# A change to a kernel

A Trainium2 kernel in raw Bass. Each change is traced through the code before it is run; then its result is given, and at the end why.

## The reference

~~~python
import numpy as np
import jax
import jax.numpy as jnp
def _softmax(x, axis=-1):
    return jax.nn.softmax(x, axis=axis)
def _gelu(x):
    return jax.nn.gelu(x, approximate=True)
def _silu(x):
    return jax.nn.silu(x)
def _sigmoid(x):
    return jax.nn.sigmoid(x)
def _layernorm(x, axis=-1, eps=1e-05):
    m = jnp.mean(x, axis=axis, keepdims=True)
    v = jnp.var(x, axis=axis, keepdims=True)
    return (x - m) / jnp.sqrt(v + eps)
def _scatter_add(tgt, idx, src, axis=0):
    return tgt.at[idx].add(src)
def _segment_sum(src, seg, n):
    return jax.ops.segment_sum(src, seg, n)
kernel_name = 'mk_conv_preact_d2_conv_nchw256_r4_98800e'
def setup_inputs(seed: int=0):
    np.random.seed(seed)
    _w = jnp.asarray
    def _rec_inputs():
        import jax
        import jax.numpy as jnp
        _gk = jax.random.key(seed)
        x = -8.268e-05 + 0.9999 * jax.random.normal(jax.random.fold_in(_gk, 1), (16, 64, 56, 56), jnp.float32)
        return x
    x = _rec_inputs()
    def _L0_conv_setup():
        import jax, jax.numpy as jnp
        import numpy as np
        B, C, H, W = (16, 64, 56, 56)
        HEADS, DH, WS = (16, 16, 7)
        EPS = 1e-06
        key = jax.random.key(seed)
        k1, k2, k3 = jax.random.split(key, 3)
        return {'x': jax.random.normal(k1, (B, C, H, W), jnp.float32), 'bn_gamma': jnp.ones((C,), jnp.float32), 'bn_beta': jnp.zeros((C,), jnp.float32), 'bn_mean': jnp.zeros((C,), jnp.float32), 'bn_var': jnp.ones((C,), jnp.float32), 'qk_w': jax.random.normal(k2, (2 * C, C), jnp.float32) * 0.02, 'v_w': jax.random.normal(k3, (C, C), jnp.float32) * 0.02}
    _L0_conv_all = _L0_conv_setup()
    _L0_conv_in = {k: v for k, v in _L0_conv_all.items() if k in ('bn_gamma', 'bn_beta', 'bn_mean', 'bn_var', 'qk_w', 'v_w')}
    del _L0_conv_all
    def _L1_conv_setup():
        import jax, jax.numpy as jnp
        import numpy as np
        KSIZE = 5
        PAD = 2
        DILATE = 1
        STRIDE = 1
        NHEADS = 8
        def extract_patches(x, ksize=KSIZE, pad=PAD, dilate=DILATE, stride=STRIDE):
            N, D, H, W = x.shape
            xp = jnp.pad(x, ((0, 0), (0, 0), (pad, pad), (pad, pad)))
            Ho = (H + 2 * pad - dilate * (ksize - 1) - 1) // stride + 1
            Wo = (W + 2 * pad - dilate * (ksize - 1) - 1) // stride + 1
            slices = []
            for i in range(ksize):
                for j in range(ksize):
                    r0, c0 = (i * dilate, j * dilate)
                    slices.append(xp[:, :, r0:r0 + (Ho - 1) * stride + 1:stride, c0:c0 + (Wo - 1) * stride + 1:stride])
            return jnp.stack(slices, axis=2)
        key = jax.random.key(seed)
        k1, k2 = jax.random.split(key)
        N, D, H, W = (8, 64, 56, 56)
        outC = 64
        x = jax.random.normal(k1, (N, D, H, W), dtype=jnp.float32)
        w_out = jax.random.normal(k2, (outC, D), dtype=jnp.float32) * (1.0 / np.sqrt(D))
        b_out = jnp.zeros((outC,), dtype=jnp.float32)
        return {'x': x, 'w_out': w_out, 'b_out': b_out}
    _L1_conv_all = _L1_conv_setup()
    _L1_conv_in = {k: v for k, v in _L1_conv_all.items() if k in ('w_out', 'b_out')}
    del _L1_conv_all
    return {'x': x, 'L0_conv_bn_gamma': _L0_conv_in['bn_gamma'], 'L0_conv_bn_beta': _L0_conv_in['bn_beta'], 'L0_conv_bn_mean': _L0_conv_in['bn_mean'], 'L0_conv_bn_var': _L0_conv_in['bn_var'], 'L0_conv_qk_w': _L0_conv_in['qk_w'], 'L0_conv_v_w': _L0_conv_in['v_w'], 'L1_conv_w_out': _L1_conv_in['w_out'], 'L1_conv_b_out': _L1_conv_in['b_out']}
def reference(x, L0_conv_bn_gamma, L0_conv_bn_beta, L0_conv_bn_mean, L0_conv_bn_var, L0_conv_qk_w, L0_conv_v_w, L1_conv_w_out, L1_conv_b_out):
    import jax
    import jax.numpy as jnp
    def _L0_conv_ref(x, bn_gamma, bn_beta, bn_mean, bn_var, qk_w, v_w):
        import jax, jax.numpy as jnp
        import numpy as np
        B, C, H, W = (16, 64, 56, 56)
        HEADS, DH, WS = (16, 16, 7)
        EPS = 1e-06
        Bb, Cc, Hh, Ww = x.shape
        scale = DH ** (-0.5)
        inv = bn_gamma / jnp.sqrt(bn_var + EPS)
        xn = (x - bn_mean[:, None, None]) * inv[:, None, None] + bn_beta[:, None, None]
        n1, n2 = (Hh // WS, Ww // WS)
        t = xn.reshape(Bb, Cc, WS, n1, WS, n2).transpose(0, 3, 5, 2, 4, 1)
        tok = t.reshape(Bb * n1 * n2, WS * WS, Cc)
        qk = (tok @ qk_w.T).reshape(-1, WS * WS, 2, HEADS, DH)
        q = qk[:, :, 0].transpose(0, 2, 1, 3)
        k = qk[:, :, 1].transpose(0, 2, 1, 3)
        attn = jax.nn.softmax(jnp.einsum('bhqd,bhkd->bhqk', q, k) * scale, axis=-1)
        v = jax.nn.relu(tok @ v_w.T).reshape(-1, WS * WS, HEADS, DH).transpose(0, 2, 1, 3)
        o = jnp.einsum('bhqk,bhkd->bhqd', attn, v)
        o = o.transpose(0, 2, 1, 3).reshape(Bb, n1, n2, WS, WS, Cc)
        out = o.transpose(0, 5, 3, 1, 4, 2).reshape(Bb, Cc, Hh, Ww)
        return out
    def _L1_conv_ref(x, w_out, b_out):
        import jax, jax.numpy as jnp
        import numpy as np
        KSIZE = 5
        PAD = 2
        DILATE = 1
        STRIDE = 1
        NHEADS = 8
        def extract_patches(x, ksize=KSIZE, pad=PAD, dilate=DILATE, stride=STRIDE):
            N, D, H, W = x.shape
            xp = jnp.pad(x, ((0, 0), (0, 0), (pad, pad), (pad, pad)))
            Ho = (H + 2 * pad - dilate * (ksize - 1) - 1) // stride + 1
            Wo = (W + 2 * pad - dilate * (ksize - 1) - 1) // stride + 1
            slices = []
            for i in range(ksize):
                for j in range(ksize):
                    r0, c0 = (i * dilate, j * dilate)
                    slices.append(xp[:, :, r0:r0 + (Ho - 1) * stride + 1:stride, c0:c0 + (Wo - 1) * stride + 1:stride])
            return jnp.stack(slices, axis=2)
        N, D, H, W = x.shape
        K2 = KSIZE * KSIZE
        hdim = D // NHEADS
        patches = extract_patches(x)
        p = patches.reshape(N, NHEADS, hdim, K2, H, W)
        q = x.reshape(N, NHEADS, hdim, 1, H, W)
        scores = (p * q).sum(axis=2, keepdims=True)
        att = jax.nn.softmax(scores, axis=3)
        out = (p * att).sum(axis=3).reshape(N, D, H, W)
        out = jnp.einsum('ndhw,od->nohw', out, w_out) + b_out[None, :, None, None]
        return out
    def _gn(v, G=32, eps=1e-05):
        B_, C_, H_, W_ = v.shape
        g = v.reshape(B_, G, C_ // G, H_, W_)
        m = jnp.mean(g, axis=(2, 3, 4), keepdims=True)
        s = jnp.var(g, axis=(2, 3, 4), keepdims=True)
        return ((g - m) / jnp.sqrt(s + eps)).reshape(v.shape)
    def _ln_c(v, eps=1e-06):
        m = jnp.mean(v, axis=1, keepdims=True)
        s = jnp.var(v, axis=1, keepdims=True)
        return (v - m) / jnp.sqrt(s + eps)
    def _ln_t(v, eps=1e-05):
        m = jnp.mean(v, axis=-1, keepdims=True)
        s = jnp.var(v, axis=-1, keepdims=True)
        return (v - m) / jnp.sqrt(s + eps)
    def _to_tokens(v):
        B_, C_, H_, W_ = v.shape
        return v.reshape(B_, C_, H_ * W_).transpose(0, 2, 1)
    def _from_tokens(t, like):
        B_, C_, H_, W_ = like.shape
        return t.transpose(0, 2, 1).reshape(B_, C_, H_, W_)
    x = x + _L0_conv_ref(_gn(x), L0_conv_bn_gamma, L0_conv_bn_beta, L0_conv_bn_mean, L0_conv_bn_var, L0_conv_qk_w, L0_conv_v_w)
    x = x + _L1_conv_ref(_gn(x), L1_conv_w_out, L1_conv_b_out)
    return x
_drawn_inputs = setup_inputs
def setup_inputs(seed=0):
    import zlib
    import numpy as np
    out = dict(_drawn_inputs(seed))
    spreads = {'L0_conv_bn_gamma': (1.0, 0.6),
     'L0_conv_bn_beta': (0.0, 0.8),
     'L0_conv_bn_mean': (0.0, 0.8),
     'L0_conv_bn_var': (1.0, 0.6),
     'L1_conv_b_out': (0.0, 0.1)}
    factors = {'L0_conv_qk_w': 8.0, 'L0_conv_v_w': 3.025}
    for name, (base, spread) in spreads.items():
        noise = np.random.default_rng([zlib.crc32(name.encode()), seed]).standard_normal(out[name].shape)
        drawn = base * np.exp(spread * noise) if base else spread * noise
        out[name] = jnp.asarray(drawn.astype(out[name].dtype))
    for name, factor in factors.items():
        out[name] = (out[name] * factor).astype(out[name].dtype)
    return out
~~~

## The kernel

This version passes the check below. Parts that the changes do not touch are left out, as marked.

~~~python
from contextlib import ExitStack
import concourse.bass as bass
from concourse import mybir
F32 = mybir.dt.float32
ALU = mybir.AluOpType
ACT = mybir.ActivationFunctionType
AX_X = mybir.AxisListType.X
P = 128
B, C, H, W = 16, 64, 56, 56
HW = H * W
BP = B // 2
BANK = 512
WS = 7
NI = H // WS
S = WS * WS
SP = 64
ELT = 4 * S
UT = 2 * ELT
HEADS_R = 8
HEADS_T = HEADS_R // 2
UNITS = BP * NI
VW = 48
ATT_SCALE = 16 ** -0.5
# ... lines 24 to 31 left out
KS = 5
R = 2
RG = 8
GR = H // RG
HR = GR + 2 * R
WP = W + 2 * R
HALO = HR * WP
RAW = HR * W
PIX = GR * W
LH = 8
# ... lines 42 to 86 stand in the diff
    order = []
# ... lines 88 to 104 stand in the diff
V_ORDER = [step for step in VECTOR_ORDER if step[0] == "value"]
RING_AT = {step: n for n, step in enumerate(RING_ORDER)}
V_AT = {step: n for n, step in enumerate(V_ORDER)}
LOADS = [("s", 0, 0), ("s", 0, 1), ("v", 0, 0), ("v", 0, 1), ("s", 1, 0), ("s", 1, 1)]
for j in range(LH - 1):
    LOADS += [("v", j + 1, 0)] + [("s", j + 2, a) for a in range(2) if j + 2 < LH] + [("v", j + 1, 1)]
# ... lines 111 to 118 stand in the diff
    earlier = [m for m in range(n) if RAW_SLOT[m] == RAW_SLOT[n]]
    return earlier[-1] if earlier else None
def merge_orders():
    TIMES = {"max": 4.6, "sub": 2.25, "reciprocal": 2.65}
    engine_of, time_of, needs, lag_of = {}, {}, {}, {}
    todo = {"dve": list(VECTOR_ORDER), "pool": list(POOL_ORDER), "pe": [], "act": []}
    def add(eng, step, time, after, lag=0.1):
        engine_of[step], time_of[step], needs[step], lag_of[step] = eng, time, [a for a in after if a], lag
        if eng in ("pe", "act"):
            todo[eng].append(step)
    def last_of(j, half):
        return [s for s in V_ORDER + RING_ORDER if s[:3] == ("value", j, half)]
    for n, step in enumerate(RING_ORDER):
        kind, j = step[:2]
        freed = ("sum", RING_ORDER[n - S_RING]) if n >= S_RING else None
        if kind == "score":
            rows, cols = shape_of(step[2])
            columns = GROUPS * rows * cols
            after = [freed, ("pixels", "s", j, step[3], GROUPS + 1)]
# ... lines 138 to 187 stand in the diff
            steps = last_of(j, half)
            for s in steps:
                earlier = None
                if s in RING_AT and RING_AT[s] > 0:
                    earlier = ("sum", RING_ORDER[RING_AT[s] - 1])
                elif s in V_AT and V_AT[s]:
                    earlier = ("sum", V_ORDER[V_AT[s] - 1])
                add("pe", ("sum", s), 1.0, [s, before, earlier])
    for n, (kind, j, a) in enumerate(LOADS):
        for piece in range(GROUPS + 2):
# ... lines 198 to 201 left out
            also = [s for s in RING_ORDER if s[:3] == ("value", j - 1, a)][-1:] if kind == "v" else []
            add("act", ("pixels", kind, j, a, piece), 0.9 if piece < GROUPS else 0.7,
                [free, ("pixels", kind, j, a, piece - 1) if piece else None,
                 ("pixels",) + LOADS[free_raw(n)] + (GROUPS - 1,) if free_raw(n) is not None else None] + also,
# ... lines 206 to 212 stand in the diff
            for step in (steps[:1] if eng in ("dve", "pool") else steps):
                if any(a not in end for a in needs[step]):
                    continue
                ready = max([end[a] for a in needs[step]], default=0.0) + lag_of[step]
# ... lines 217 to 219 left out
        (start, _, _), eng, step = best
        todo[eng].remove(step)
        free[eng] = end[step] = start + time_of[step]
        orders[eng].append(step)
    sync = [(end[("pixels",) + LOADS[free_raw(n)] + (GROUPS - 1,)], ("load", n)) for n in range(SLOTS_AT_FIRST, len(LOADS))]
# ... lines 225 to 231 stand in the diff
    return orders
ORDERS = merge_orders()
def build(nc, x, bn_gamma, bn_beta, bn_mean, bn_var, qk_w, v_w, w_out, b_out, out):
    x1_flat = nc.dram_tensor("x1_dram", (1, 2 * C * BP * HW + 2 * R * W), F32).ap()
    x1_dram = x1_flat[0:1, R * W:R * W + 2 * C * BP * HW].rearrange("o (p bp n) -> p (o bp) n", p=2 * C, bp=BP)
    attn_dram = nc.dram_tensor("attn_dram", (2, C, BP, RG, PIX), F32).ap()
    x_rows = x.rearrange("(bp b2) c h w -> (b2 c) bp (h w)", b2=2)
    out_rows = out.rearrange("(bp b2) c h w -> (b2 c) bp (h w)", b2=2)
    attn_rows = attn_dram.rearrange("b2 c bp rg n -> (b2 c) bp (rg n)")
    with ExitStack() as ctx:
        def sem(name):
            return ctx.enter_context(nc.semaphore(name))
        consts = ctx.enter_context(nc.sbuf_tensor("consts", [P, 2400], F32))
        arena = ctx.enter_context(nc.sbuf_tensor("arena", [P, ROOM], F32))
        PS = ctx.enter_context(nc.psum_tensor("PS", [P, 8, BANK], F32))
# ... lines 247 to 251 left out
        def room(n):
            used[1] += n
            assert used[1] <= ROOM, used[1]
            return arena[:, used[1] - n:used[1]]
        ident = const(P)
# ... lines 257 to 277 left out
        no_rows = const(R * W)
        t_scale, t_bias, t_tmp = const(BP), const(BP), const(BP)
        fold = w_nat_all[:, PIX:PIX + GROUP]
        par_s = chunk_stats[:, 0:2 * 2 * LH * GROUPS].rearrange("p (n q g) -> p n q g", n=2, g=GROUPS)
        xs = room(BP * HW).rearrange("p (b n) -> p b n", b=BP)
# ... lines 283 to 294 left out
        raw = [room(CH * RAW) for _ in range(2)]
        xs_halves = room(2 * GROUPS * HALO).rearrange("p (a g h w) -> p a g h w", a=2, g=GROUPS, h=HR)
        sc = [room(NK * PIX).rearrange("p (k n) -> p k n", k=NK)]
        early_pairs = used[1] // HW
        ring = [room(TILE) for _ in range(S_RING)]
        xv = room(HD * HALO).rearrange("p (c h w) -> p c h w", c=HD, h=HR)
# ... lines 301 to 306 stand in the diff
        used[1] = 0
        x1_in = [room(HW) for _ in range(BP)]
        at_in = [room(HW) for _ in range(BP)]
        x_loaded = [sem(f"x_loaded{i}") for i in range(BP)]
# ... lines 311 to 340 left out
        added = sem("added")
        pair_ready = sem("pair_ready")
        sel_done = sem("sel_done")
        row_par_ready = sem("row_par_ready")
# ... lines 345 to 358 stand in the diff
        lsub_done = sem("lsub_done")
        lexp_done = sem("lexp_done")
        total_done = sem("total_done")
        lden_done = sem("lden_done")
# ... lines 363 to 369 left out
        o_stored = [sem(f"o_stored{half}") for half in range(2)]
# ... lines 371 to 376 left out
        def unit_pixels(u):
            off = (u // NI) * HW + (u % NI) * W
# ... lines 379 to 397 left out
        def await_ring_tile(eng, step):
            n = RING_AT[step]
            if n < 2 * S_TILES:
                eng.wait_ge(dve_score, n + 1)
            else:
                eng.wait_ge(pool_tile, n + 1 - 2 * S_TILES)
        def await_scores_made(eng, j, a):
            await_ring_tile(eng, ("score", j, S_TILES - 1, a))
        def await_half_made(eng, j, half):
            eng.wait_ge(v_made, 1 + max(n for n, step in enumerate(V_ORDER) if step[:3] == ("value", j, half)))
            if POOL_SHARE[j][half]:
                await_ring_tile(eng, ("value", j, half, POOL_SHARE[j][half][-1]))
        def await_half_summed(eng, j, half):
            eng.wait_ge(v_summed, 1 + max(n for n, step in enumerate(V_ORDER) if step[:3] == ("value", j, half)))
            if POOL_SHARE[j][half]:
                eng.wait_ge(ring_summed, 1 + RING_AT[("value", j, half, POOL_SHARE[j][half][-1])])
        def await_room_for_half(eng, j, half):
            if j:
                eng.wait_ge(o_stored[half], STORES * j)
# ... lines 417 to 428 stand in the diff
        def over_channels(weight):
            return weight.rearrange("p (h w) -> p h w", w=W).unsqueeze(1).to_broadcast([P, CH, GR, W])
        def by_channel(tile):
            return tile.rearrange("p (c h w) -> p c h w", c=CH, h=GR)
        @block.sync
        def _(sp):
            sp.dma_start(xs[:, 0, :], x_rows[:, 0, :]).then_inc(x_loaded[0], 16)
            sp.wait_ge(w_zeroed, 1)
            for b2 in range(2):
                rows = slice(b2 * C, (b2 + 1) * C)
                sp.dma_start(w_nat[b2][:, rows], qk_w).then_inc(par_loaded, 16)
                sp.dma_start(w_nat[2][rows, rows], v_w).then_inc(par_loaded, 16)
                sp.dma_start(w_nat[3][rows, rows], w_out).then_inc(par_loaded, 16)
                for n, v in enumerate((bn_gamma, bn_beta, bn_mean, bn_var, b_out)):
                    sp.dma_start(par[rows, n:n + 1], v.rearrange("(c o) -> c o", o=1)).then_inc(par_loaded, 16)
            for bp in range(1, BP):
                sp.dma_start(xs[:, bp, :], x_rows[:, bp, :]).then_inc(x_loaded[bp], 16)
            sp.wait_ge(no_rows_ready, 1)
            sp.dma_start(x1_flat[0:1, 0:R * W], no_rows[0:1, :]).then_inc(edges_stored, 16)
# ... lines 448 to 462 stand in the diff
                for b2 in range(2):
                    off = (b2 * C + j * HD + a * CH) * BP * HW
                    at = x1_flat[0:1, off:off + 1]
                    src = bass.AP(at.tensor, at.offset, [[PIX, C], [BP * HW, CH], [1, RAW]])
                    sp.dma_start(buf[b2 * C:(b2 + 1) * C], src).then_inc(raw_loaded[RAW_SLOT[n]], 16)
            def load(n):
                if n >= SLOTS_AT_FIRST:
                    sp.wait_ge(scaled[RAW_SLOT[n]], RAW_TURN[n])
                if LOADS[n][0] == "s":
                    for g in range(GROUPS):
                        load_for_scores(n, g)
                else:
                    load_for_values(n)
            def spread(j):
                sp.wait_ge(lden_done, j + 1)
                if j:
                    sp.wait_ge(out_scaled, 2 * j)
                for i in range(GROUPS):
                    for c in range(CH):
                        sp.dma_start(lden_of_rows[c * GROUP:(c + 1) * GROUP, i],
                                     lden[i * GROUP:(i + 1) * GROUP]).then_inc(lden_spread, 16)
            def store_half(j, half):
                if (j, half) == LATE:
                    sp.wait_ge(out_norm, 1)
                else:
# ... lines 488 to 515 stand in the diff
            def reload_x1(bp):
                sp.dma_start(x1_in[bp], x1_dram[:, bp, :]).then_inc(x1_reloaded[bp], 16)
            def reload_early():
                for a in range(2):
                    await_scores_made(sp, LH - 1, a)
                sp.wait_ge(total_done, LH - 1)
                sp.wait_ge(weight_placed, V_AT[V_ORDER[-1]] + 1 - sum(step[1] == LH - 1 for step in V_ORDER))
# ... lines 523 to 548 left out
        def _(pool):
# ... lines 550 to 599 left out
            def expand_keys(k, up):
                b2, e = k // 2, k % 2
# ... lines 602 to 616 left out
                        pool.wait_ge(s_done, 4 * u + k - 3)
                    expand_keys(k, up)
                    if k == 1 and not (isinstance(u, int) and u < 2):
                        add_residual(u - 2, up)
# ... lines 621 to 627 stand in the diff
                i = nc.gpsimd.memset(q[:, :, :, R + W:WP], 0.0)
            i.then_inc(pads_zeroed, 1)
            pool.wait_ge(pads_zeroed, 1)
            def room_in_ring(step):
                if RING_AT[step] >= S_RING:
                    pool.wait_ge(ring_summed, RING_AT[step] + 1 - S_RING)
            def score_product(step):
                _, j, t, a = step
# ... lines 636 to 638 left out
                tile, x_part, by = score_operands(step)
                nc.gpsimd.tensor_tensor(tile, x_part, by, ALU.mult).then_inc(pool_tile, 1)
            def value_product(step):
                _, j, half, k = step
                pool.wait_ge(xv_ready[half], j + 1)
# ... lines 644 to 651 stand in the diff
                nc.gpsimd.tensor_tensor(o_loc[half], o_loc[half], lden_of_rows, ALU.mult).then_inc(out_scaled, 1)
            for step in POOL_ORDER:
                if step[0] == "score":
                    score_product(step)
# ... lines 656 to 660 left out
        def _(act):
# ... lines 662 to 727 left out
            def normalise_pixels(kind, j, a, piece):
# ... lines 729 to 737 left out
                if piece < CH:
                    if kind == "s":
                        scale, bias = (par_s[:, m, 2 * j + a, piece:piece + 1] for m in range(2))
                    else:
                        chan = j * HD + a * CH + piece
                        scale, bias = (row_par[:, m * C + chan:m * C + chan + 1] for m in range(2))
                    i = nc.scalar.activation(dst[:, piece, :, R:R + W], buf[:, piece], ACT.Identity, bias=bias, scale=scale)
                    if piece == CH - 1:
                        i.then_inc(scaled[RAW_SLOT[n]], 1)
                    return
                end = piece - CH
                if end == 0:
                    act.wait_ge(scaled[RAW_SLOT[n]], RAW_TURN[n] + 1)
                h = (0, R + GR)[end]
                rows = dst[:, :, h:h + R, R:R + W]
# ... lines 753 to 780 stand in the diff
                v = sc[j % 2][:, m * KS:(m + 1) * KS, :].rearrange("p k n -> p (k n)")
                nc.scalar.activation(v, v, ACT.Exp).then_inc(lexp_done, 1)
            def place_weight(n):
                _, j, _, k = V_ORDER[n]
                if k % KS == 0 or n == 0 or V_ORDER[n - 1][2] != V_ORDER[n][2]:
                    act.wait_ge(lexp_done, SUB_PARTS * j + k // KS + 1)
                if n >= W_BANKS:
                    act.wait_ge(v_made, n + 1 - W_BANKS)
                nc.scalar.activation(PS[:, 2 + n % W_BANKS, 0:PIX], sc[j % 2][:, k, :], ACT.Copy).then_inc(weight_placed, 1)
            def evict_half(j, half):
                await_half_summed(act, j, half)
                await_room_for_half(act, j, half)
                nc.scalar.activation(o_loc[half], PS[:, 4:8, 0:PIX], ACT.Copy).then_inc(evicted, 1)
            for step in ORDERS["act"]:
                if step[0] == "pixels":
# ... lines 796 to 801 stand in the diff
                    place_weight(step[1])
                else:
                    evict_half(*step[1:])
        @block.vector
        def _(dve):
# ... lines 807 to 931 left out
            for g in range(GROUPS):
                for c in range(CH):
                    src = PS[g * GROUP:(g + 1) * GROUP, 2, 0:2 * C].rearrange("p (n q c) -> p n q c", n=2, c=CH)
# ... lines 935 to 938 left out
            def score_product(task):
                _, j, t, a = task
                if t == 0:
                    dve.wait_ge(xs_ready[a], 1)
                if RING_AT[task] >= S_RING:
                    dve.wait_ge(ring_summed, RING_AT[task] + 1 - S_RING)
                tile, x_part, by = score_operands(task)
# ... lines 946 to 952 stand in the diff
                                        AX_X, ALU.max).then_inc(lmax_done, 1)
            def subtract_part(j, m):
                if m == 0:
                    dve.wait_ge(lmax_done, MAX_PARTS * (j + 1))
# ... lines 957 to 959 left out
            def value_product(task):
                _, j, half, k = task
# ... lines 962 to 1001 left out
        def _(pe):
# ... lines 1003 to 1108 left out
            nc.tensor.transpose(PS[0:2 * BP, 1, 0:P], g_pair, ident).then_inc(sel_done, 1)
            pe.wait_ge(pair_ready, 2)
            for n in range(2):
                for b2 in range(2):
# ... lines 1113 to 1144 stand in the diff
                _, j, half, k = task
                if task in V_AT:
                    n = V_AT[task]
                    pe.wait_ge(v_made, n + 1)
                    tile = v_tiles[n % V_RING]
                else:
                    await_ring_tile(pe, task)
# ... lines 1152 to 1156 left out
                for i in range(GROUPS):
                    for c in range(CH):
                        src, dst = slice(i * GROUP, (i + 1) * GROUP), slice(c * GROUP, (c + 1) * GROUP)
                        mm = nc.tensor.matmul(PS[dst, 4 + i, 0:PIX], ident[src, src], tile[src, c * PIX:(c + 1) * PIX],
                                              start=done == 0, stop=done == NK - 1)
                mm.then_inc(v_summed if task in V_AT else ring_summed, 1)
            for step in ORDERS["pe"]:
                if step[0] == "total":
                    total(*step[1:])
# ... lines 1166 to 1173 stand in the diff
                    if bp:
                        pe.wait_ge(fin_ready, 2 * bp + g - 1)
                    for k in range(4 * g, 4 * g + 4):
                        i = nc.tensor.matmul(PS[:, k, 0:PIX], wout_T, at_in[bp][:, k * PIX:(k + 1) * PIX],
# ... lines 1178 to 1181 left out
def kernel(**inputs):
# ... lines 1183 to 1188 left out
    for name in _INS:
        a = _np.ascontiguousarray(inputs[name])
        arrays[f"in_{name}_dram"] = a
        args.append(nc.dram_tensor(f"in_{name}_dram", a.shape, _mybir.dt.from_np(a.dtype), kind="ExternalInput").ap())
    args.append(nc.dram_tensor("out_dram", (B, C, H, W), _mybir.dt.float32, kind="ExternalOutput").ap())
# ... lines 1194 to 1196 left out
~~~

## The check

Each version is built for the chip and then run in the instruction-level simulator with its race detector on. The run must end, and the outputs must be finite and agree with the reference within bounds. A version can fail by a data race, a semaphore race, a deadlock, NaN or inf, wrong values, a read of memory that it has not written, or a refusal by the build. The simulator fills memory that was never written with NaN and refuses most reads of bytes that still belong to an earlier tile.

## Change 1, to the kernel above

~~~diff
--- before.py
+++ after.py
@@ -42,45 +42,37 @@
 HD = C // LH
 NK = KS * KS
 CH = HD // 2
-TILE = CH * (GR + R) * (W + R)
-HALF_PLANE = [(0, 0), (0, 1), (0, 2)] + [(dy, dx) for dy in (1, 2) for dx in range(-2, 3)]
+TILE = CH * (GR + R) * W
+HALF_PLANE = [(dy, dx) for dy in (2, 1) for dx in range(-2, 3)] + [(0, 2), (0, 1), (0, 0)]
 ALL_SHIFTS = [(dy, dx) for dy in range(-2, 3) for dx in range(-2, 3)]
 def slot_of(dy, dx):
     return (dy + R) * KS + dx + R
-def region(dy, dx):
-    rows = GR + dy
-    c0 = min(R, R - dx)
-    return R - dy, rows, c0, W + abs(dx)
-def segments(rows, cols):
-    if rows * cols <= BANK:
-        return [(0, rows)]
-    half = (rows + 1) // 2
-    return [(0, half), (half, rows)]
+def mirrored_columns(dx):
+    return max(0, dx), max(0, -dx), W - abs(dx)
 S_TILES = len(HALF_PLANE)
-UNITS_OF = [(t, s) for t, (dy, dx) in enumerate(HALF_PLANE) for s in range(len(segments(*region(dy, dx)[1::2])))]
-S_UNITS = len(UNITS_OF)
 GROUPS = 4
 GROUP = P // GROUPS
-STORES = 16 * GROUPS * CH
+STORES = 16 * GROUPS
 ROOM = 50800
 SPREADS = 16 * GROUPS * GROUPS
 MAX_PARTS, SUB_PARTS = 4, KS
 S_RING, V_RING = 3, 3
 W_BANKS = 2
-RECIPROCAL_AT = 47
+RECIPROCAL_AT = 5
 SCALE_AT = [1, 3]
-SHARE_AT = [9, 17]
-POOL_SHARE = [[range(0), range(0)]] * (LH - 1) + [[range(16, NK), range(16, NK)]]
+SHARE_AT = 10
+POOL_SHARE = [[(16, 17), (21, 22)]] * (LH - 1) + [[range(18, NK), range(15, NK)]]
 LATE = (LH - 1, 1)
 def shape_of(t):
-    _, rows, _, cols = region(*HALF_PLANE[t])
-    return rows, cols
+    return GR + HALF_PLANE[t][0], W
+def t_dy(t):
+    return HALF_PLANE[t][0]
 def vector_order():
     order = [("score", 0, t, a) for t in range(S_TILES) for a in range(2)]
     for j in range(LH):
         order += [("max", j, m) for m in range(MAX_PARTS)] + [("sub", j, m) for m in range(SUB_PARTS)]
         own = [("value", j, half, k) for half in range(2) for k in range(NK) if k not in POOL_SHARE[j][half]]
-        at = RECIPROCAL_AT * len(own) // (2 * NK)
+        at = len(own) - RECIPROCAL_AT
         order += own[:at] + [("reciprocal", j)] + own[at:]
     return order + [("norm",) + LATE]
 def pool_order():
@@ -88,17 +80,17 @@
     for j in range(1, LH + 1):
         own = [[("value", j - 1, half, k) for k in POOL_SHARE[j - 1][half]] for half in range(2)]
         if j == LH:
-            order += own[0][:2] + [("scale", j - 2, 0), ("scale", j - 2, 1)] + own[0][2:] + own[1] + [("scale", LH - 1, 0)]
+            order += [("scale", j - 2, 0), ("scale", j - 2, 1)] + own[0] + own[1] + [("scale", LH - 1, 0)]
             break
         for n, (t, a) in enumerate((t, a) for t in range(S_TILES) for a in range(2)):
             if j > 1 and n in SCALE_AT:
                 order.append(("scale", j - 2, SCALE_AT.index(n)))
             order.append(("score", j, t, a))
-            for half in range(2):
-                if n >= SHARE_AT[half] and (n - SHARE_AT[half]) % 2 == 0:
-                    order += own[half][:1]
-                    own[half] = own[half][1:]
-        assert not own[0] and not own[1]
+            if n >= SHARE_AT and (n - SHARE_AT) % 2 == 0:
+                order += own[0][:1]
+                own[0] = own[0][1:]
+        order += own[1]
+        assert not own[0]
     return order
 VECTOR_ORDER, POOL_ORDER = vector_order(), pool_order()
 RING_ORDER = VECTOR_ORDER[:2 * S_TILES] + [step for step in POOL_ORDER if step[0] != "scale"]
@@ -111,8 +103,7 @@
 SLOTS_AT_FIRST = 4
 RAW_SLOT = [n if n < SLOTS_AT_FIRST else n % 2 for n in range(len(LOADS))]
 RAW_TURN = [RAW_SLOT[:n].count(slot) for n, slot in enumerate(RAW_SLOT)]
-EARLY_DMAS = 2 * GROUPS * CH
-LOAD_DMAS = [EARLY_DMAS if n == 0 else GROUPS * CH if kind == "s" else 2 for n, (kind, _, _) in enumerate(LOADS)]
+LOAD_DMAS = [GROUPS if kind == "s" else 2 for kind, _, _ in LOADS]
 def loaded_by(n):
     return 16 * sum(LOAD_DMAS[m] for m in range(n + 1) if RAW_SLOT[m] == RAW_SLOT[n])
 def free_raw(n):
@@ -138,50 +129,43 @@
             if n < 2 * S_TILES:
                 add("dve", step, 0.15 + 1.04e-3 * columns, after)
             else:
-                add("pool", step, 0.25 + 1.95e-3 * columns, after)
+                add("pool", step, 0.15 + (1.7 if t_dy(step[2]) == 0 else 2.2 if HALF_PLANE[step[2]][1] == 0 else 1.82) * 1e-3 * columns, after)
         else:
-            add("pool", step, 3.3, [freed, ("pixels", "v", j, step[2], CH + 1), ("exp", j, step[3] // KS)])
+            add("pool", step, 3.0, [freed, ("pixels", "v", j, step[2], CH + 1), ("exp", j, step[3] // KS)])
     for n, step in enumerate(V_ORDER):
-        add("dve", step, 1.8, [("sum", V_ORDER[n - V_RING]) if n >= V_RING else None, ("weight", n),
+        add("dve", step, 1.76, [("sum", V_ORDER[n - V_RING]) if n >= V_RING else None, ("weight", n),
                                ("pixels", "v", step[1], step[2], CH + 1)])
-        add("act", ("weight", n), 0.52, [("exp", step[1], step[3] // KS), V_ORDER[n - W_BANKS] if n >= W_BANKS else None])
+        add("act", ("weight", n), 0.48, [("exp", step[1], step[3] // KS), V_ORDER[n - W_BANKS] if n >= W_BANKS else None])
     for j in range(LH):
         for m in range(MAX_PARTS):
-            add("dve", ("max", j, m), TIMES["max"], [("copy", j, S_UNITS - 1)])
+            add("dve", ("max", j, m), TIMES["max"], [("copy", j, S_TILES - 1)])
         for m in range(SUB_PARTS):
             add("dve", ("sub", j, m), TIMES["sub"], [("max", j, MAX_PARTS - 1)])
             add("act", ("exp", j, m), 1.85, [("sub", j, m)])
-        add("dve", ("reciprocal", j), TIMES["reciprocal"], [("total", j, NK - 1)])
+        add("dve", ("reciprocal", j), TIMES["reciprocal"], [("total", j, SUB_PARTS - 1)])
         for half in range(2):
             summed = [("sum", s) for s in last_of(j, half)]
             if (j, half) == LATE:
                 add("dve", ("norm", j, half), 1.85, summed + [("reciprocal", j)], 3.0)
                 continue
             add("act", ("evict", j, half), 1.6, summed + [("scale", j - 1, half) if j else None], 0.1)
-            add("pool", ("scale", j, half), 3.4, [("evict", j, half), ("reciprocal", j)], 5.0)
-        for k in range(NK):
-            add("pe", ("total", j, k), 0.72, [("exp", j, k // KS), ("sub", j, SUB_PARTS - 1), ("total", j, k - 1) if k else None])
-        for u, (t, s) in enumerate(UNITS_OF):
+            add("pool", ("scale", j, half), 3.0, [("evict", j, half), ("reciprocal", j)], 5.0)
+        for m in range(SUB_PARTS):
+            add("pe", ("total", j, m), 3.4, [("exp", j, m), ("sub", j, SUB_PARTS - 1), ("total", j, m - 1) if m else None])
+        cleared = [("total", j - 2, SUB_PARTS - 1)] if j >= 2 else [("pixels", "v", 0, 1, CH + 1)]
+        if j >= 2:
+            cleared += [("weight", n) for n, v in enumerate(V_ORDER) if v[1] == j - 2][-1:]
+            cleared += [s for s in RING_ORDER if s[:2] == ("value", j - 2)][-1:]
+        add("act", ("borders", j), 1.0, cleared)
+        for t in range(S_TILES):
             rows, cols = shape_of(t)
-            lo, hi = segments(rows, cols)[s]
-            last = s == len(segments(rows, cols)) - 1
-            before = ("copy", j, u - 1) if u else ("copy", j - 1, S_UNITS - 1) if j else None
+            before = ("copy", j, t - 1) if t else ("copy", j - 1, S_TILES - 1) if j else None
             for a in range(2):
-                made = ("score", j, t, a)
-                here = ("sum", made) if last else ("part", made)
-                n = RING_AT[made]
-                earlier = ("sum", RING_ORDER[n - 1]) if n and not (a == 1 and not last) else None
-                if last and a == 0:
-                    earlier = ("part", ("score", j, t, 1)) if s else earlier
-                if a == 1 and not last:
-                    earlier = ("part", ("score", j, t, 0))
-                add("pe", here, 0.3 + 1.67e-3 * (hi - lo) * cols, [made, before, earlier], 1.0 if j else 0.1)
-            ends = ("sum", ("score", j, t, 1)) if last else ("part", ("score", j, t, 1))
-            copies = 1 if t == 0 else 2
-            add("act", ("copy", j, u), copies * (0.2 + 0.83e-3 * min(PIX, (hi - lo) * W)),
-                [ends] + ([("weight", n) for n, v in enumerate(V_ORDER) if v[1] == j - 2][-1:] if j >= 2 else [])
-                + ([("total", j - 2, NK - 1)] if j >= 2 else [("pixels", "v", 0, 1, GROUPS + 1)])
-                + ([s for s in RING_ORDER if s[:2] == ("value", j - 2)][-1:] if j >= 2 else []), 0.6 if j else 0.1)
+                n = RING_AT[("score", j, t, a)]
+                add("pe", ("sum", ("score", j, t, a)), 0.2 + 1.67e-3 * rows * cols,
+                    [("score", j, t, a), before, ("sum", RING_ORDER[n - 1]) if n else None], 0.6 if j else 0.1)
+            add("act", ("copy", j, t), (1 if HALF_PLANE[t] == (0, 0) else 2) * 0.5,
+                [("sum", ("score", j, t, 1)), ("borders", j)], 0.4 if j else 0.1)
     for j in range(LH):
         for half in range(2):
             before = ("evict", j, 0) if half else ("evict", j - 1, 1) if j else None
@@ -206,7 +190,7 @@
                 0.3 + (10.0 if free_raw(n) is not None and not piece else 0.0))
     end, free = {}, {eng: 0.0 for eng in todo}
     orders = {eng: [] for eng in todo}
-    rank = {"weight": 0, "exp": 1, "evict": 1, "sum": 0, "part": 1, "copy": 2, "total": 3, "pixels": 4}
+    rank = {"weight": 0, "exp": 1, "evict": 1, "sum": 0, "copy": 2, "total": 3, "borders": 3, "pixels": 4}
     while any(todo.values()):
         best = None
         for eng, steps in todo.items():
@@ -225,7 +209,7 @@
     sync += [(end[("reciprocal", j)], ("spread", j)) for j in range(LH)]
     sync += [(end[("norm", j, half) if (j, half) == LATE else ("scale", j, half)], ("store", j, half))
              for j in range(LH) for half in range(2)]
-    sync.append((max(end[("score", LH - 1, S_TILES - 1, 1)], end[("total", LH - 2, NK - 1)],
+    sync.append((max(end[("score", LH - 1, S_TILES - 1, 1)], end[("total", LH - 2, SUB_PARTS - 1)],
                      end[("weight", V_AT[("value", LH - 1, 0, 0)] - 1)], end[("pixels",) + LOADS[-1] + (GROUPS - 1,)]),
                  ("reload",)))
     orders["sp"] = [step for _, step in sorted(sync)]
@@ -301,6 +285,7 @@
         sc.append(room(NK * PIX).rearrange("p (k n) -> p k n", k=NK))
         raw += [sc[1].rearrange("p k n -> p (k n)")[:, n * CH * RAW:(n + 1) * CH * RAW] for n in range(2)]
         v_tiles = [room(CH * PIX) for _ in range(V_RING)]
+        room(2)
         lden_of_rows = room(GROUPS * PIX).rearrange("p (i n) -> p i n", i=GROUPS)
         o_loc = [room(CH * PIX).rearrange("p (c n) -> p c n", c=CH) for _ in range(2)]
         smax, lsum = PS[:, 1, 0:PIX], PS[:, 1, 0:PIX]
@@ -345,14 +330,13 @@
         no_rows_ready = sem("no_rows_ready")
         edges_stored = sem("edges_stored")
         pads_zeroed = sem("pads_zeroed")
-        x1_stored = sem("x1_stored")
+        x1_stored = [sem(f"x1_stored{late}") for late in range(2)]
         raw_loaded = [sem(f"raw_loaded{n}") for n in range(SLOTS_AT_FIRST)]
         scaled = [sem(f"scaled{n}") for n in range(SLOTS_AT_FIRST)]
         xs_ready = [sem(f"xs_ready{a}") for a in range(2)]
         xv_ready = [sem(f"xv_ready{a}") for a in range(2)]
         dve_score = sem("dve_score")
         pool_tile = sem("pool_tile")
-        part_summed = sem("part_summed")
         ring_summed = sem("ring_summed")
         sc_copied = sem("sc_copied")
         lmax_done = sem("lmax_done")
@@ -417,12 +401,13 @@
         def score_operands(step):
             _, j, t, a = step
             dy, dx = HALF_PLANE[t]
-            r0, rows, c0, cols = region(dy, dx)
+            r0, rows = R - dy, GR + dy
             X = xs_halves[:, a]
-            tile = ring[RING_AT[step] % S_RING][:, 0:GROUPS * rows * cols]
-            return (tile.rearrange("p (g h w) -> p g h w", g=GROUPS, h=rows),
-                    X[:, :, r0:r0 + rows, c0:c0 + cols],
-                    X[:, :, r0 + dy:r0 + dy + rows, c0 + dx:c0 + dx + cols])
+            tile = ring[RING_AT[step] % S_RING][:, 0:GROUPS * rows * W]
+            here, there = X[:, :, r0:r0 + rows, R:R + W], X[:, :, R:R + rows, R + dx:R + dx + W]
+            if dx == -1:
+                here, there = there, here
+            return tile.rearrange("p (g h w) -> p g h w", g=GROUPS, h=rows), here, there
         def shifted_values(half, k):
             dy, dx = ALL_SHIFTS[k]
             return xv[:, half * CH:(half + 1) * CH, R + dy:R + dy + GR, R + dx:R + dx + W]
@@ -448,15 +433,13 @@
             sp.dma_start(x1_flat[0:1, R * W + 2 * C * BP * HW:], no_rows[0:1, :]).then_inc(edges_stored, 16)
             def store_x1(bp):
                 sp.wait_ge(added, NI * (bp + 1))
-                sp.dma_start(x1_dram[:, bp, :], xs[:, bp, :]).then_inc(x1_stored, 16)
-            def load_for_scores(n, g, r0=0, r1=GROUP):
+                sp.dma_start(x1_dram[:, bp, :], xs[:, bp, :]).then_inc(x1_stored[bp > BP // 2], 16)
+            def load_for_scores(n, g):
                 _, j, a = LOADS[n]
-                for c in range(CH):
-                    off = ((g // 2 * C + j * HD + a * CH + c) * BP + BP // 2 * (g % 2)) * HW + r0 * PIX
-                    at = x1_flat[0:1, off:off + 1]
-                    src = bass.AP(at.tensor, at.offset, [[PIX, r1 - r0], [1, RAW]])
-                    sp.dma_start(raw[RAW_SLOT[n]][c * GROUP + r0:c * GROUP + r1, g * RAW:(g + 1) * RAW],
-                                 src).then_inc(raw_loaded[RAW_SLOT[n]], 16)
+                off = ((g // 2 * C + j * HD + a * CH) * BP + BP // 2 * (g % 2)) * HW
+                at = x1_flat[0:1, off:off + 1]
+                src = bass.AP(at.tensor, at.offset, [[BP * HW, CH], [PIX, GROUP], [1, RAW]])
+                sp.dma_start(raw[RAW_SLOT[n]][:, g * RAW:(g + 1) * RAW], src).then_inc(raw_loaded[RAW_SLOT[n]], 16)
             def load_for_values(n):
                 _, j, a = LOADS[n]
                 buf = raw[RAW_SLOT[n]].rearrange("p (c n) -> p c n", c=CH)
@@ -488,28 +471,22 @@
                     sp.wait_ge(out_scaled, 2 * j + half + 1)
                 for i in range(GROUPS):
                     b2, first = i * GROUP // C, i * GROUP % C
-                    for c in range(CH):
-                        dst = attn_dram[b2, j * HD + half * CH + c].rearrange("bp rg n -> (bp rg) n")
-                        sp.dma_start(dst[first:first + GROUP], o_loc[half][c * GROUP:(c + 1) * GROUP, i]).then_inc(o_stored[half], 16)
-            for bp in range(BP - 1):
+                    dst = attn_dram[b2, j * HD + half * CH:j * HD + half * CH + CH].rearrange("c bp rg n -> c (bp rg) n")
+                    sp.dma_start(dst[:, first:first + GROUP], o_loc[half][:, i]).then_inc(o_stored[half], 16)
+            for bp in range(BP // 2 + 1):
                 store_x1(bp)
             sp.wait_ge(edges_stored, 32)
-            sp.wait_ge(x1_stored, 16 * (BP - 1))
+            sp.wait_ge(x1_stored[0], 16 * (BP // 2 + 1))
             sp.wait_ge(x1_stats, 2 * NI)
-            missing = [(BP - 1) * RG % GROUP - 1 if g % 2 else 0 for g in range(GROUPS)]
-            for g in range(GROUPS):
-                if g % 2:
-                    load_for_scores(0, g, 0, missing[g])
-                else:
-                    load_for_scores(0, g, 1, GROUP)
-            store_x1(BP - 1)
-            sp.wait_ge(x1_stored, 16 * BP)
-            for g in range(GROUPS):
-                if g % 2:
-                    load_for_scores(0, g, missing[g], GROUP)
-                else:
-                    load_for_scores(0, g, 0, 1)
-            load(1)
+            for n in range(2):
+                for g in range(0, GROUPS, 2):
+                    load_for_scores(n, g)
+            for bp in range(BP // 2 + 1, BP):
+                store_x1(bp)
+            sp.wait_ge(x1_stored[1], 16 * (BP // 2 - 1))
+            for n in range(2):
+                for g in range(1, GROUPS, 2):
+                    load_for_scores(n, g)
             sp.wait_ge(x1_stats, UNITS)
             for n in range(2, SLOTS_AT_FIRST):
                 load(n)
@@ -621,7 +598,8 @@
             units(pool, unit, peel=2)
             add_residual(UNITS - 2, 0)
             add_residual(UNITS - 1, 1)
-            pool.wait_ge(x1_stored, 16 * BP)
+            pool.wait_ge(x1_stored[0], 16 * (BP // 2 + 1))
+            pool.wait_ge(x1_stored[1], 16 * (BP // 2 - 1))
             pool.wait_ge(x1_stats, UNITS)
             for q in (xs_halves.rearrange("p a g h w -> p (a g) h w"), xv):
                 nc.gpsimd.memset(q[:, :, :, 0:R], 0.0)
@@ -644,8 +622,10 @@
                 pool.wait_ge(lexp_done, SUB_PARTS * j + k // KS + 1)
                 room_in_ring(step)
                 tile = by_channel(ring[RING_AT[step] % S_RING][:, 0:CH * PIX])
-                nc.gpsimd.tensor_tensor(tile, shifted_values(half, k), over_channels(sc[j % 2][:, k, :]),
-                                        ALU.mult).then_inc(pool_tile, 1)
+                by = shifted_values(half, k), over_channels(sc[j % 2][:, k, :])
+                if ALL_SHIFTS[k][1] == -1:
+                    by = by[::-1]
+                nc.gpsimd.tensor_tensor(tile, *by, ALU.mult).then_inc(pool_tile, 1)
             def scale_half(j, half):
                 pool.wait_ge(evicted, 2 * j + half + 1)
                 pool.wait_ge(lden_spread, SPREADS * (j + 1))
@@ -753,28 +733,29 @@
                 i = nc.scalar.activation(rows, rows, ACT.Copy, scale=edge[:, end:end + 1])
                 if end == 1:
                     i.then_inc((xs_ready if kind == "s" else xv_ready)[a], 1)
-            def copy_scores(j, u):
-                t, s = UNITS_OF[u]
-                dy, dx = HALF_PLANE[t]
-                r0, rows, c0, cols = region(dy, dx)
-                segs = segments(rows, cols)
-                if s == len(segs) - 1:
-                    act.wait_ge(ring_summed, RING_AT[("score", j, t, 1)] + 1)
-                else:
-                    act.wait_ge(part_summed, j * (S_UNITS - S_TILES) + u - t + 1)
-                if u == 0 and j >= 2:
+            def clear_borders(j):
+                if j >= 2:
                     act.wait_ge(total_done, j - 1)
                     for half in range(2):
                         if POOL_SHARE[j - 2][half]:
                             await_ring_tile(act, ("value", j - 2, half, POOL_SHARE[j - 2][half][-1]))
-                a, b = segs[s]
-                src = PS[:, 0, 0:(b - a) * cols].rearrange("p (h w) -> p h w", w=cols)
-                for sy, sx, py, px in {(dy, dx, 0, 0), (-dy, -dx, -dy, -dx)}:
-                    top, left = R + py - r0, R + px - c0
-                    dst = sc[j % 2][:, slot_of(sy, sx), :].rearrange("p (h w) -> p h w", w=W)
-                    lo, hi = max(a, top), min(b, top + GR)
-                    if lo < hi:
-                        i = nc.scalar.activation(dst[:, lo - top:hi - top], src[:, lo - a:hi - a, left:left + W], ACT.Copy)
+                for dx in (-2, -1, 1, 2):
+                    slots = sorted(slot_of(-dy, -dx) for dy, x in HALF_PLANE if x == dx)
+                    n, width = len(slots), abs(dx)
+                    first = 0 if dx > 0 else W - width
+                    maps = sc[j % 2][:, slots[0]:slots[-1] + 1:KS].rearrange("p n (h w) -> p n h w", w=W)
+                    nc.scalar.activation(maps[:, :, :, first:first + width],
+                                         no_rows[:, 0:n * GR * width].rearrange("p (n h w) -> p n h w", n=n, h=GR), ACT.Copy)
+            def copy_scores(j, t):
+                dy, dx = HALF_PLANE[t]
+                act.wait_ge(ring_summed, RING_AT[("score", j, t, 1)] + 1)
+                src = PS[:, 0, 0:(GR + dy) * W].rearrange("p (h w) -> p h w", w=W)
+                dst = sc[j % 2][:, slot_of(dy, dx), :].rearrange("p (h w) -> p h w", w=W)
+                i = nc.scalar.activation(dst, src[:, dy:dy + GR], ACT.Copy)
+                if (dy, dx) != (0, 0):
+                    to, at, width = mirrored_columns(dx)
+                    dst = sc[j % 2][:, slot_of(-dy, -dx), :].rearrange("p (h w) -> p h w", w=W)
+                    i = nc.scalar.activation(dst[:, :, to:to + width], src[:, 0:GR, at:at + width], ACT.Copy)
                 i.then_inc(sc_copied, 1)
             def exponentials_of_part(j, m):
                 act.wait_ge(lsub_done, SUB_PARTS * j + m + 1)
@@ -796,6 +777,8 @@
                     normalise_pixels(*step[1:])
                 elif step[0] == "copy":
                     copy_scores(*step[1:])
+                elif step[0] == "borders":
+                    clear_borders(step[1])
                 elif step[0] == "exp":
                     exponentials_of_part(*step[1:])
                 elif step[0] == "weight":
@@ -946,7 +929,7 @@
                 nc.vector.tensor_tensor(tile, x_part, by, ALU.mult).then_inc(dve_score, 1)
             def max_part(j, m):
                 if m == 0:
-                    dve.wait_ge(sc_copied, S_UNITS * (j + 1))
+                    dve.wait_ge(sc_copied, S_TILES * (j + 1))
                 w = PIX // MAX_PARTS
                 nc.vector.tensor_reduce(smax[:, m * w:(m + 1) * w],
                                         sc[j % 2][:, :, m * w:(m + 1) * w].rearrange("p k n -> p n k"),
@@ -1113,32 +1096,24 @@
                     i = nc.tensor.matmul(PS[b2 * C:(b2 + 1) * C, 2, n * C:(n + 1) * C], row_sel[0:2 * BP, n * C:(n + 1) * C],
                                          pair_T[0:2 * BP, b2 * C:(b2 + 1) * C], start=True, stop=True)
             i.then_inc(sel_done, 1)
-            def sum_scores(task, segment):
+            def sum_scores(task):
                 _, j, t, a = task
+                if a == 0 and (j or t):
+                    pe.wait_ge(sc_copied, j * S_TILES + t)
+                await_ring_tile(pe, task)
                 rows, cols = shape_of(t)
-                u = UNITS_OF.index((t, segment))
-                lo, hi = segments(rows, cols)[segment]
-                last = segment == len(segments(rows, cols)) - 1
-                if a == 0 and (j or u):
-                    pe.wait_ge(sc_copied, j * S_UNITS + u)
-                if segment == 0:
-                    await_ring_tile(pe, task)
                 tile = ring[RING_AT[task] % S_RING]
                 for g in range(GROUPS):
-                    mm = nc.tensor.matmul(PS[g * GROUP:(g + 1) * GROUP, 0, 0:(hi - lo) * cols], fold,
-                                          tile[:, (g * rows + lo) * cols:(g * rows + hi) * cols],
-                                          start=a == 0, stop=a == 1)
-                if last:
-                    mm.then_inc(ring_summed, 1)
-                elif a == 1:
-                    mm.then_inc(part_summed, 1)
-            def total(j, k):
-                if k == 0:
+                    mm = nc.tensor.matmul(PS[g * GROUP:(g + 1) * GROUP, 0, 0:rows * cols], fold,
+                                          tile[:, g * rows * cols:(g + 1) * rows * cols], start=a == 0, stop=a == 1)
+                mm.then_inc(ring_summed, 1)
+            def total(j, m):
+                if m == 0:
                     pe.wait_ge(lsub_done, SUB_PARTS * (j + 1))
-                if k % KS == 0:
-                    pe.wait_ge(lexp_done, SUB_PARTS * j + k // KS + 1)
-                mm = nc.tensor.matmul(lsum, ident, sc[j % 2][:, k, :], start=k == 0, stop=k == NK - 1)
-                if k == NK - 1:
+                pe.wait_ge(lexp_done, SUB_PARTS * j + m + 1)
+                for k in range(m * KS, (m + 1) * KS):
+                    mm = nc.tensor.matmul(lsum, ident, sc[j % 2][:, k, :], start=k == 0, stop=k == NK - 1)
+                if m == SUB_PARTS - 1:
                     mm.then_inc(total_done, 1)
             summed = {}
             def sum_values(task):
@@ -1166,8 +1141,7 @@
                 elif step[1][0] == "value":
                     sum_values(step[1])
                 else:
-                    t = step[1][2]
-                    sum_scores(step[1], len(segments(*shape_of(t))) - 1 if step[0] == "sum" else 0)
+                    sum_scores(step[1])
             for bp in range(BP):
                 pe.wait_ge(attn_loaded[bp], 16)
                 for g in range(2):
~~~

### Trace

1. The hunks in order.
 - Constants: `TILE` becomes 4·9·56 = 2016. `HALF_PLANE` is reordered. `region`, `segments` and `UNITS_OF` go. `STORES` becomes 64. The pool shares and `RECIPROCAL_AT` change.
 - `pool_order`: new interleaving of value and scale steps.
 - `LOAD_DMAS`: 4 per score load, `EARLY_DMAS` gone.
 - `merge_orders`: one score unit per shift, totals in five parts, a new `borders` step.
 - Arena: `room(2)` before `lden_of_rows`.
 - Semaphores: `x1_stored` becomes two, `part_summed` goes.
 - `score_operands`: columns always R to R+W, operands swapped at dx = -1.
 - SP: one DMA per group in `load_for_scores`, one per group in `store_half`, new early-load sequence.
 - Pool: waits on both `x1_stored`, operand swap in `value_product`.
 - ACT: `clear_borders` and a new `copy_scores`.
 - DVE: the maximum waits on `S_TILES*(j+1)`.
 - PE: `sum_scores` unsegmented, `total` by parts.

2. Shapes. Does a score tile fit its bank and ring slot? The largest is dy = 2: rows = 9, rows·W = 504 ≤ 512 columns in bank 0, and 4·504 = 2016 = `TILE`. It fits exactly.

3. Space. The printed rooms from offset 0 are:
 - raw 2·2464 = 4928
 - `xs_halves` 5280, to 10208
 - `sc[0]` 9800, to 20008
 - ring 6048, to 26056
 - `xv` 5280, to 31336
 - `sc[1]` 9800, to 41136
 - `v_tiles` 4704, to 45840
 - the pad 2, to 45842
 - `lden_of_rows` 1568, to 47410
 - `o_loc` 3136, to 50546

 In bytes that is 202184 of 203200. The passing layout needed 214 floats more, 50760, so a start at 0 is the only one that fits. `raw` therefore lies over `xs`.

4. Mirrored scores. The tile at row i holds y = i - dy, so the direct map is rows dy to dy+7. The mirror at (y, x) is the direct map at (y-dy, x-dx), which is rows 0 to 7. For dx = 2, `mirrored_columns` gives to 2, at 0, width 54, and the border is columns 0 and 1. For dx = -1 it gives to 0, at 1, width 55, and the border is column 55. Slots for dx = 1 are 1, 6, 11; for dx = -1 they are 3, 8; each steps by `KS`. Every map column is written once. The source of zeros is `no_rows[:, 0:42]` at most, inside 112. Its memset is left out, so whether it covers all partitions cannot be read here.

5. Does `clear_borders(1)` overwrite raw slots 2 and 3, which live in `sc[1]`? The added need `("pixels", "v", 0, 1, CH + 1)` places it after both value loads are normalised on ACT, whose own wait on `scaled` before their edge rows covers its reads of both slots. For j ≥ 2 it waits on `total_done` and on the Pool tiles of j-2. The weights of j-2 are ACT reads, and ACT's own waits on `v_made` before the later weights cover its reads of the slots that are cleared. Nothing is left open there.

6. Counts. `sc_copied` rises once per shift. The tile for t waits for j·13 + t, and the maximum waits for 13(j+1). `ring_summed` rises once for every (t, a). `total` issues k = 0 to 24 with start at 0 and stop at 24, and one increment. `o_stored` gets 4·16 = 64 per half, equal to `STORES`. These agree.

7. Operand form. `raw[...][:, g*RAW:...]` is [128, 616], while `src` is [4, 32, 616]; the store pairs [4, 32, 392] with [128, 392]. Element order agrees, since partition = c·32 + r. Whether the builder takes unequal ranks is not visible; the Trainium skill does not say.

8. Do the early loads destroy unsaved `xs`? Slots 0 and 1 cover floats 0 to 4928, that is bp 0 and 1 (to 6272). SP has waited `x1_stored[0]` ≥ 80, bp 0 to 4, and `x1_stats` ≥ 16, units of bp 0 and 1. The destination is safe.

9. Do the early loads read only stored DRAM? Take g = 0, n = 0, a = 0: off = c·BP·HW = c·25088. `x1_dram` begins at R·W = 112 inside `x1_flat`, so row r reads x1 positions off - 112 + 392r up to off + 504 + 392r.
 - Last row r = 31: the end is 12656, 112 past 4·3136 = 12544, inside bp 4. That is covered by `range(BP // 2 + 1)`.
 - First row r = 0: it starts at off - 112. For c = 1 that is positions 24976 to 25088, which are channel 0, bp 7, last two image rows.

 Only channel 0 of b2 = 0 starts in the zero edge.

10. Who writes bp 7? `store_x1(7)`, issued after these loads, behind `sp.wait_ge(added, 64)`. The removed code loaded even groups with `load_for_scores(0, g, 1, GROUP)` and fetched row 0 only after `x1_stored` ≥ 16·BP. The new loop `for g in range(0, GROUPS, 2): load_for_scores(n, g)` takes row 0 too, for both n.

11. Does anything order the read against the later write? Between them SP waits only on `added`, which counts residual additions and does not depend on `raw_loaded`. Both DMAs are on the SP queue, and the Trainium skill's DMA page ("Two DMAs through the same engine are not ordered") says nothing orders DMAs across the 16 engines; the completion semaphore is the ordering available. No wait on `raw_loaded` stands between load and store. For c = 1, 2, 3 in g = 0, and for all four c in g = 2, the load reads 112 floats that `store_x1(7)` writes.

12. Is the content harmless because the edge factor is zero? Row 0 is the top of an image, and `nc.scalar.activation(rows, rows, ACT.Copy, scale=edge...)` multiplies by 0. At issue time only 40 units of `added` need be complete, so bp 7 is normally unwritten and NaN is fetched; NaN·0 stays NaN and would reach the scores. This is a second face of the same fault, consumed only after `xs_ready`, later than the store.

13. Odd groups: rows start at bp 4 and reach 112 back into bp 3, and at r = 31 reach 112 past bp 7 into the next channel's bp 0 or the trailing edge. All are stored by then, since both `x1_stored` waits and the `edges_stored` wait have passed.

14. Weighing. The unordered DRAM pair of steps 9 to 11 exists on every schedule: an early even-group load against `store_x1(BP - 1)`. The unwritten read and the NaN from it come from the same line; the NaN-filled bytes are merely copied by the DMA, and the conflicting store precedes their use by ACT. The race is forecast as the first report, with a never-written read or NaN as the alternatives. The rank question of step 7 is a smaller risk.

Verdict before the run: it fails with a data race (chance of passing: 9 in 100).

### Result

The version produced NaN or inf.

~~~text
NonfiniteError: x1_dram has 336 nan elements, 0.4261363636363636%
~~~

## Trying a fix

Steps 10 to 12 found it: row 0 of g = 0 reads unwritten bp 7 rows for c = 1, 2, 3, so 3·112 = 336 NaN, 0.426 % of 128·616. Only each early row's first R*W floats must wait for `store_x1(7)`, for both n.

~~~diff
--- before.py
+++ after.py
@@ -104,5 +104,5 @@
 RAW_SLOT = [n if n < SLOTS_AT_FIRST else n % 2 for n in range(len(LOADS))]
 RAW_TURN = [RAW_SLOT[:n].count(slot) for n, slot in enumerate(RAW_SLOT)]
-LOAD_DMAS = [GROUPS if kind == "s" else 2 for kind, _, _ in LOADS]
+LOAD_DMAS = [GROUPS + (GROUPS // 2 if n < 2 else 0) if kind == "s" else 2 for n, (kind, _, _) in enumerate(LOADS)]
 def loaded_by(n):
     return 16 * sum(LOAD_DMAS[m] for m in range(n + 1) if RAW_SLOT[m] == RAW_SLOT[n])
@@ -435,10 +435,10 @@
                 sp.wait_ge(added, NI * (bp + 1))
                 sp.dma_start(x1_dram[:, bp, :], xs[:, bp, :]).then_inc(x1_stored[bp > BP // 2], 16)
-            def load_for_scores(n, g):
+            def load_for_scores(n, g, lo=0, hi=RAW):
                 _, j, a = LOADS[n]
-                off = ((g // 2 * C + j * HD + a * CH) * BP + BP // 2 * (g % 2)) * HW
+                off = ((g // 2 * C + j * HD + a * CH) * BP + BP // 2 * (g % 2)) * HW + lo
                 at = x1_flat[0:1, off:off + 1]
-                src = bass.AP(at.tensor, at.offset, [[BP * HW, CH], [PIX, GROUP], [1, RAW]])
-                sp.dma_start(raw[RAW_SLOT[n]][:, g * RAW:(g + 1) * RAW], src).then_inc(raw_loaded[RAW_SLOT[n]], 16)
+                src = bass.AP(at.tensor, at.offset, [[BP * HW, CH], [PIX, GROUP], [1, hi - lo]])
+                sp.dma_start(raw[RAW_SLOT[n]][:, g * RAW + lo:g * RAW + hi], src).then_inc(raw_loaded[RAW_SLOT[n]], 16)
             def load_for_values(n):
                 _, j, a = LOADS[n]
@@ -481,9 +481,11 @@
             for n in range(2):
                 for g in range(0, GROUPS, 2):
-                    load_for_scores(n, g)
+                    load_for_scores(n, g, R * W, RAW)
             for bp in range(BP // 2 + 1, BP):
                 store_x1(bp)
             sp.wait_ge(x1_stored[1], 16 * (BP // 2 - 1))
             for n in range(2):
+                for g in range(0, GROUPS, 2):
+                    load_for_scores(n, g, 0, R * W)
                 for g in range(1, GROUPS, 2):
                     load_for_scores(n, g)
~~~

The early DMAs now start at each channel's own bp 0 and end inside bp 4, all stored. The 112-float upper halos follow both `x1_stored` waits, which removes the NaN read and the race with the last store. Each of the first two loads makes six DMAs, and `LOAD_DMAS` says six; the left-out ACT wait likely uses `loaded_by`. The never-run borders, whose zeros come from `no_rows`, are the main remaining risk. Chance of passing: 80 in 100.

The patched version passed the check.

The run confirms the split, the count of six and the borders; it was not run on a chip. The patch cures the fault, but "Only each early row's first R*W floats must wait" is false: just row 0 of each channel needed it, and not even that in channel 0 of b2 = 0, whose halo is the stored zero edge; later rows' halos lie in stored bp 0 to 4. Those halos give up their early start, and each even group costs a second DMA. The use of `loaded_by` on ACT was a guess at left-out lines.

## Why change 1 failed

The rule comes from the check's text: memory never written is NaN, so a load of DRAM must come after the completed store of every byte it reads, halo included. The old kernel kept it by starting its early even-group loads at row 1, with `load_for_scores(0, g, 1, GROUP)`, and by fetching row 0 only after `sp.wait_ge(x1_stored, 16 * BP)`.

On a chip the stale bytes are multiplied by `edge`, whose values are left out. If the factor is zero, only stale NaN or inf bits would do harm, so the chip's outcome is unclear.

The trace in hindsight. Steps 9, 10 and 12 found the bytes, the missing store and the NaN. Step 14 went wrong in the choice of report: "The race is forecast as the first report", because the NaN bytes "are merely copied by the DMA". It assumed that a copy is not examined and that the conflicting store counts first.

The printed order pointed the other way. The load precedes `store_x1(7)` on the SP queue, so when it reads, the second access of the pair need not exist yet, while the bytes are already unwritten. Step 12's remark that they are "consumed only after `xs_ready`, later than the store" does not help, since a later store to DRAM does not change what is already in `raw`. It is also false of ACT, whose activations read `raw` before the one that raises `xs_ready`; only the score products come after `xs_ready`.

The race of step 11 is a sound reading of the code, but no run shows it reported; the patched version does not have it, because the halo loads follow both `x1_stored` waits. The rank doubt of step 7 did not stop the patched version, which still pairs three-dimensional sources with two-dimensional slices of `raw`.

To carry over. When loads with a halo are issued before the last store, work out the first and last row of every channel against what is stored. If the missing store is issued later on the same queue, expect the unwritten read to be reported before the race.
